# A change to a kernel

A Trainium2 kernel in Tile. Each change is traced through the code before it is run; then its result is given, and at the end why.

## The kernel

This version passes the check below. Parts that the changes do not touch are left out, as marked.

~~~python
import math
from contextlib import ExitStack
import numpy as np
import concourse.bass as bass
import concourse.bacc as bacc
import concourse.tile as tile
from concourse import mybir
from concourse.bass_utils import run_bass_kernel_spmd
from concourse.masks import make_identity
from concourse._compat import with_exitstack
F32 = mybir.dt.float32
I32 = mybir.dt.int32
U32 = mybir.dt.uint32
F32R = mybir.dt.float32r
BF16 = mybir.dt.bfloat16
AF = mybir.ActivationFunctionType
ALU = mybir.AluOpType
AX = mybir.AxisListType
PSUM = bass.MemoryType.PSUM
P = 128
T = 256
H = 16
D = 8
BT = 4
BLK = BT * P
E0, FF = 8, 512
E1 = 15
HID = 384
GRP = 4
EPS = 1e-5
NEG = -1e30
ROWS = ("b_v0", "b_c", "gamma", "beta", "b_v3", "b_proj", "b_router", "b_r2")
def head_of(m, j):
    return 8 * (m // 2) + 2 * j + m % 2
PERM = np.array([D * head_of(m, j) + d for m in range(4) for j in range(4) for d in range(D)])
def tables(nb):
# ... lines 37 to 46 left out
    which, sign = (p % D) % (D // 2), np.where(p % D < D // 2, f(1), f(-1))
    t["turn"] = (np.cos(ang2).astype(f)[:, which] + np.sin(ang2).astype(f)[:, which] * sign).T
    shift = np.stack([-((inner == 2 * m) | (inner == 2 * m + 1)).astype(f) for m in range(4)], 1)
    own = {"shift": np.repeat(shift[:, :, None], P, 2)}
# ... lines 51 to 59 left out
    own["fixed"] = np.broadcast_to(np.tile(fixed.reshape(1, 1, P), (1, 2, 1)), (P, 2, P))
# ... lines 61 to 63 left out
    t["place"] = p[:, None].astype(f)
    t["tiles"] = np.broadcast_to(np.arange(64, dtype=f), (P, 64))
    t["upper"] = (p[:, None] < p[None, :]).astype(f)
    t["pick8"] = np.broadcast_to(np.arange(E0, 0, -1, dtype=f), (P, E0))
    t["pick15"] = np.broadcast_to(np.arange(E1, 0, -1, dtype=f), (P, E1))
    at, n = {}, 0
    for k, v in t.items():
        at[k] = (n, n + v.shape[1])
        n += v.shape[1]
    return np.ascontiguousarray(np.concatenate(list(t.values()), 1), dtype=f), at, own
@with_exitstack
def four_layers(ctx: ExitStack, tc: tile.TileContext, a: dict, out: bass.AP, at: dict):
    nc = tc.nc
    V, S, G, PE = nc.vector, nc.scalar, nc.gpsimd, nc.tensor
    N = a["x"].shape[0]
    NT = N // P
    NBLK = N // BLK
    CAP = max(math.ceil(N * 2 * 1.25 / E0), 1)
    const = ctx.enter_context(tc.tile_pool(name="const", bufs=1))
    wts = ctx.enter_context(tc.tile_pool(name="wts", bufs=1))
    work = ctx.enter_context(tc.tile_pool(name="work", bufs=2))
    small = ctx.enter_context(tc.tile_pool(name="small", bufs=3))
    ps = ctx.enter_context(tc.tile_pool(name="ps", bufs=1, space=PSUM))
    dram = ctx.enter_context(tc.tile_pool(name="dram", bufs=2, space=bass.MemoryType.DRAM))
    def two_banks(name):
        return ps.tile([P, 2, BLK], F32, tag="s", bufs=3, name=name)
    def one_bank(name):
        return ps.tile([P, BLK], F32, tag="o", bufs=1, name=name)
    def av_bank(name):
        return ps.tile([P, BLK], F32, tag="av", bufs=1, name=name)
    xb = [const.tile([P, BT, P], F32, tag=f"x{i}", name=f"x{i}") for i in range(NBLK)]
    def load_x(i):
        nc.sync.dma_start(
            xb[i], a["x"][i * BLK : (i + 1) * BLK, :].rearrange("(t p) d -> p t d", p=P)
        )
    def load(name, shape=None, src=None, dtype=F32, tag=None):
        src = a[name] if src is None else src
        t = wts.tile(list(shape or src.shape), dtype, tag=tag or name, name=name)
        nc.sync.dma_start(t, src)
        return t
    for i in range(NBLK):
        load_x(i)
    tab = load("tables")
    def c(name):
        return tab[:, at[name][0] : at[name][1]]
    cols = load("cols")
    rows_w = a["rows"].shape[1]
    rows_t = load("rows", (P, rows_w), a["rows"].partition_broadcast(P))
    row = {}
    n = 0
# ... lines 114 to 128 left out
    ident = const.tile([P, P], F32, tag="ident", name="ident")
    make_identity(nc, ident)
    ones = const.tile([P, P], F32, tag="ones", name="ones")
    V.memset(ones, 1.0)
    vaug = []
    for i in range(2):
        t = const.tile([P, BT, H // 2, 48], F32, tag=f"vaug{i}", name=f"vaug{i}")
# ... lines 136 to 140 left out
    for i in range(2):
        t = const.tile([P, 2, P], F32, tag=f"maxs{i}", name=f"maxs{i}")
        nc.sync.dma_start(t, a["fixed"])
        maxs.append(t)
    def rounded(name):
        raw = work.tile(list(a[name].shape), F32, tag="e", bufs=4, name=f"{name}_raw")
        nc.sync.dma_start(raw, a[name])
        t = const.tile(list(a[name].shape), F32R, tag=name, name=name)
        G.tensor_copy(t, raw)
        return t
    shift, shift3, slopes = rounded("shift"), rounded("shift3"), rounded("slopes")
    half = {}
    for name in ("ident", "later", "laterT"):
        src = ident
        if name in a:
            src = work.tile([P, P], F32, tag="e", bufs=4, name=f"{name}_raw")
            nc.sync.dma_start(src, a[name])
        half[name] = const.tile([P, P], BF16, tag=f"{name}16", name=f"{name}16")
        G.tensor_copy(half[name], src)
    def inverse_root(var, n, name):
        def thin(tag, dtype=F32):
            return small.tile([P, n], dtype, tag=tag, bufs=2, name=f"{tag}_{name}")
# ... lines 163 to 166 left out
        for _ in range(3):
# ... lines 168 to 171 left out
        return y
    def normalize(srcs, dst_of, name):
        n = len(srcs) * BT
        mv = small.tile([P, n, 2], F32, tag="mv", name=f"mv_{name}")
        for i, src in enumerate(srcs):
            st = small.tile([P, BT, 6], F32, tag="bnst", name=f"bnst_{name}_{i}")
            for t in range(BT):
                V.bn_stats(st[:, t, :], src[:, t, :])
                V.bn_aggr(mv[:, i * BT + t, :], st[:, t, :])
        rs = inverse_root(mv[:, :, 1], n, name)
        for i, src in enumerate(srcs):
            dst = dst_of(i)
            for t in range(BT):
                k = i * BT + t
                V.tensor_scalar(
                    dst[:, t, :], src[:, t, :], mv[:, k, 0:1], rs[:, k : k + 1], ALU.subtract, ALU.mult
                )
    xn, xT = {}, {}
    def transposed(l, i):
        tr = one_bank(f"trx{l}_{i}_{nc.next_id()}")
        for t in range(BT):
            PE.transpose(tr[:, t * P : (t + 1) * P], xn[l, i][:, t, :], ident)
        tag, bufs = ("xT", 2) if l % 2 == 0 else ("xTo", 2)
        xT[l, i] = work.tile([P, BLK], F32, tag=tag, bufs=bufs, name=f"xT{l}_{i}_{nc.next_id()}")
        S.copy(xT[l, i], tr)
    def pre_norm(l, i):
        tag, bufs = ("xn", NBLK) if l < 3 else ("xno", 1)
        xn[l, i] = work.tile([P, BT, P], F32, tag=tag, bufs=bufs, name=f"xn{l}_{i}")
        normalize([xb[i]], lambda k: xn[l, i], f"{l}_{i}")
        transposed(l, i)
    def route(l, n, ne, k, logits, bias, pick, gates, chosen=None):
        nm = f"{l}_{n}_{nc.next_id()}"
        all_ = work.tile([P, 2, 2 * n * ne], F32, tag="e", bufs=4, name=f"all_{nm}") if l == 0 else None
        def wide(tag):
            if all_ is None:
                return small.tile([P, n, ne], F32, tag=tag, bufs=1, name=f"{tag}_{nm}")
            k = ("lg", "pr", "cur", "sel").index(tag)
            return all_.rearrange("p a (b n e) -> p (a b) n e", b=2, e=ne)[:, k]
        def thin(tag):
            return small.tile([P, n], F32, tag=tag, bufs=2, name=f"{tag}_{nm}")
        def over(x):
            return x.unsqueeze(2).to_broadcast([P, n, ne])
        def along(x):
            return x.unsqueeze(1).to_broadcast([P, n, ne])
        lg = wide("lg")
        if bias is None:
            V.tensor_copy(lg, logits)
        else:
            V.tensor_tensor(lg, logits, along(bias), ALU.add)
        mx = thin("mx")
        V.tensor_reduce(mx, lg, AX.X, ALU.max)
        V.tensor_tensor(lg, lg, over(mx), ALU.subtract)
        S.activation(lg, lg, AF.Exp)
        sm = thin("sm")
        V.tensor_reduce(sm, lg, AX.X, ALU.add)
# ... lines 227 to 231 left out
        for i in range(k):
            mx = thin("mx")
            V.tensor_reduce(mx, cur, AX.X, ALU.max)
            key = wide("lg")
            V.tensor_tensor(key, cur, over(mx), ALU.is_equal)
            V.tensor_tensor(key, key, along(pick), ALU.mult)
            mk = thin("mk")
            V.tensor_reduce(mk, key, AX.X, ALU.max)
            hot = wide("hot") if chosen is None else chosen[i]
            V.tensor_tensor(hot, key, over(mk), ALU.is_equal)
            if i < k - 1:
                nxt = wide("cur") if i == 0 else cur
# ... lines 244 to 251 left out
    def capacity(g):
        def wide(name):
            return work.tile([P, E0, NT], F32, tag="cap", bufs=3, name=name)
        def over(x):
            return x.unsqueeze(2).to_broadcast([P, E0, NT])
        def total(x, name):
            part = small.tile([P, E0], F32, tag="cap_part", name=f"part_{name}")
            V.tensor_reduce(part, x, AX.X, ALU.add)
            tot = one_bank(f"tot_{name}")
            PE.matmul(tot[:, :E0], ones, part, start=True, stop=True)
            return tot[:, :E0]
        thr = const.tile([P, E0], I32, tag="cap_thr", name="cap_thr")
        V.memset(thr, 0)
        cmp = wide("cap_cmp")
        for bit in range(29, -1, -1):
            cand = small.tile([P, E0], I32, tag="cap_cand", name=f"cand{bit}")
# ... lines 268 to 270 left out
            hit = small.tile([P, E0], I32, tag="cap_hit", name=f"hit{bit}")
# ... lines 272 to 275 left out
        above = wide("cap_above")
        V.tensor_tensor(above, g, tf, ALU.is_gt)
        V.tensor_tensor(cmp, g, tf, ALU.is_equal)
        room = const.tile([P, E0], F32, tag="cap_room", name="cap_room")
        V.tensor_scalar(room, total(above, "above"), -1.0, float(CAP), ALU.mult, ALU.add)
        run, _ = ranks(cmp, E0, NT, "cap")
# ... lines 282 to 285 left out
    def ranks(m, ne, n, name):
# ... lines 287 to 290 left out
        keep = work.tile([P, ne, n], F32, tag="pick", bufs=1, name=f"keep_{name}")
        V.memset(keep, 1.0)
        V.memset(keep[:, :, 0:1], 0.0)
        run = work.tile([P, ne, n], F32, tag="rank", bufs=1, name=f"rank_{name}")
        runf = run.rearrange("p e t -> p (e t)")
        V.tensor_tensor_scan(runf, keep.rearrange("p e t -> p (e t)"), sums[:, :w], 0.0, ALU.mult, ALU.add)
        counts = small.tile([P, ne], F32, tag="counts", bufs=2, name=f"counts_{name}")
# ... lines 298 to 303 left out
    def per_choice(hot, x, ne, n, name):
        t = work.tile([P, n, ne], F32, tag="pick", bufs=1, name=f"pick_{name}")
        V.tensor_tensor(t, hot, x.rearrange("p e t -> p t e"), ALU.mult)
        got = small.tile([P, n], F32, tag="picked", bufs=6, name=f"picked_{name}")
        V.tensor_reduce(got, t, AX.X, ALU.add)
        return got
    def indices(n, tag, name, bufs):
        return small.tile([P, n], U32, tag=tag, bufs=bufs, name=name)
    def scatter(rows, idx, l, blks, name):
        for n, i in enumerate(blks):
            for t in range(BT):
                k = n * BT + t
                yield 1.5
                x = G.indirect_dma_start(
                    out=rows[:, :], out_offset=bass.IndirectOffsetOnAxis(ap=idx[:, k : k + 1], axis=0),
                    in_=xn[l, i][:, t, :], in_offset=None, bounds_check=rows.shape[0] - 1, oob_is_err=False,
                )
                tc.add_to_no_dep_group(name, x.ins)
                tc.declare_no_dep(x.ins, group=name, reason="no row is written twice")
    def slots(name, rows, result, at_tile, w, nf, w1s, w2s, bias):
        one = len(w1s) == 1
        xs = work.tile([P, BT, P], F32, tag="xs", bufs=2, name=f"xs_{name}")
        view = lambda d: d[at_tile * P : (at_tile + w) * P, :].rearrange("(t p) d -> p t d", p=P)
        nc.sync.dma_start(xs[:, :w, :], view(rows))
        tr = one_bank(f"trs_{name}")
        for t in range(w):
            PE.transpose(tr[:, t * P : (t + 1) * P], xs[:, t, :], ident)
        xg = work.tile([P, BLK], F32, tag="xg", bufs=2, name=f"xg_{name}")
        S.copy(xg[:, : w * P], tr[:, : w * P])
        yield 0.2 * w
        if one:
            hs = []
            for f in range(0, nf, 2):
# ... lines 337 to 342 left out
                h = work.tile([P, 2, BLK], F32, tag="hT", bufs=3, name=f"h_{name}_{f}")
                S.activation(h[:, :, : w * P], ph[:, :, : w * P], AF.Relu)
                hs.append(h)
                yield 0.45 * w
            part = lambda t, f: hs[f // 2][:, f % 2, t * P : (t + 1) * P]
        else:
            ph = two_banks(f"ph_{name}")
            h = work.tile([P, 2, BLK], F32, tag="hT", bufs=3, name=f"h_{name}")
            at_ = lambda x, c: x[:, c // BT, c % BT * P : (c % BT + 1) * P]
            for t in range(w):
                for f in range(nf):
                    PE.matmul(
                        at_(ph, t * nf + f), w1s[t][:, f * P : (f + 1) * P], xg[:, t * P : (t + 1) * P],
                        start=True, stop=True,
                    )
            for t in range(w):
                for f in range(nf):
                    S.activation(at_(h, t * nf + f), at_(ph, t * nf + f), AF.Relu, bias=bias[t][:, f : f + 1])
            yield 0.25 * w * nf
            part = lambda t, f: at_(h, t * nf + f)
        po = one_bank(f"po_{name}")
        for t in range(w):
# ... lines 365 to 369 left out
        ys = work.tile([P, BT, P], F32, tag="ys", bufs=2, name=f"ys_{name}")
        S.copy(ys[:, :w, :].rearrange("p t d -> p (t d)"), po[:, : w * P])
        nc.sync.dma_start(view(result), ys[:, :w, :])
        yield 0.22 * w * nf
    def combine(i, result, choices, name):
        for t in range(BT):
            for k, (idx, gate) in enumerate(choices(t)):
                y = work.tile([P, P], F32, tag="yg", bufs=4, name=f"yg_{name}_{t}{k}")
                G.indirect_dma_start(
                    out=y, out_offset=None, in_=result[:, :],
                    in_offset=bass.IndirectOffsetOnAxis(ap=idx, axis=0),
                )
                V.scalar_tensor_tensor(xb[i][:, t, :], y, gate, xb[i][:, t, :], ALU.mult, ALU.add)
            yield 1.5
    def spread(l, i, src, name, inner):
        mem = dram.tile([P, 2, 2, BLK], F32, tag=name, name=f"{name}m_{l}_{i}")
        for rep in range(2):
            nc.sync.dma_start(mem[:, rep, :, :] if inner else mem[:, :, rep, :], src.bitcast(F32))
        return mem.rearrange("(m d) a b t -> (d a b) m t", m=4)
    def fetch(l, b, h):
        got = []
        for name, rows in zip("qk", qk[l, b // 2]):
            dst = work.tile([P, 2, T], F32R, tag=f"{name}x", bufs=5, name=f"{name}x_{l}_{b}{h}")
            at_ = b % 2 * T
            nc.sync.dma_start(dst.bitcast(F32), rows[:, 2 * h : 2 * h + 2, at_ : at_ + T])
            got.append(dst)
        fetched[l, b, h] = got
        yield 0
    def halves(l, i, s):
        return work.tile([P, 2, BLK], F32R, tag="half", bufs=1, name=f"half{s}_{l}_{i}")
    def queries_keys(l, i):
        got = []
        for s in range(2):
            x = halves(l, i, s)
            if l == 0:
                parts = []
                pqs = two_banks(f"pq{s}_{l}_{i}")
                for k, ang in enumerate(("cos", "sin")):
                    pq = pqs[:, k, :]
                    PE.matmul(
                        pq, wa0[:, (2 * s + k) * P : (2 * s + k + 1) * P], xT[l, i], start=True, stop=True
                    )
                    u = work.tile([P, BLK], F32, tag="blk", bufs=4, name=f"rope{s}{k}_{i}")
                    V.scalar_tensor_tensor(
                        u.rearrange("p (b t) -> p b t", t=T),
                        pq.rearrange("p (b t) -> p b t", t=T),
                        cols[:, 2 * s + k : 2 * s + k + 1],
                        c(ang).unsqueeze(1).to_broadcast([P, BLK // T, T]),
                        ALU.add,
# ... lines 419 to 422 left out
                f = work.tile([P, BLK], F32, tag="blk", bufs=4, name=f"rope2{s}_{i}")
                G.tensor_tensor(f, parts[0], parts[1], ALU.add)
                S.copy(x[:, 0, :], f)
                G.tensor_tensor(x[:, 1, :], f, x[:, 0, :].bitcast(F32), ALU.subtract)
            else:
                w = wa2 if l == 2 else wa3
                pq = one_bank(f"pq{s}_{l}_{i}")
                PE.matmul(pq, w[:, s * P : (s + 1) * P], xT[l, i], start=True, stop=True)
                for b in range(BLK // T):
                    k = slice(b * T, (b + 1) * T)
                    if l == 2:
                        turn = c("turn")[:, i * (BLK // T) + b : i * (BLK // T) + b + 1]
                        S.activation(x[:, 0, k], pq[:, k], AF.Copy, scale=turn)
                        V.scalar_tensor_tensor(
                            x[:, 1, k], pq[:, k], turn, x[:, 0, k].bitcast(F32), ALU.mult, ALU.subtract
                        )
                if l == 3:
# ... lines 440 to 443 left out
                    )
            got.append(spread(l, i, x, "qk"[s], s == 1))
            yield 2
        qk[l, i] = got
    def values(l, i):
        w = {0: wa0[:, 4 * P : 5 * P], 2: wa2[:, 2 * P : 3 * P], 3: wa3[:, 2 * P : 3 * P]}[l]
        pv = one_bank(f"pv{l}_{i}")
        for t in range(BT):
            PE.matmul(pv[:, t * P : (t + 1) * P], xT[l, i][:, t * P : (t + 1) * P], w, start=True, stop=True)
        va = vaug[i % 2]
        for k in range(2):
            src = pv.rearrange("p (t h k d) -> p t h k d", t=BT, k=2, d=D)[:, :, :, k, :]
            dst = va[:, :, :, 32 * k : 32 * k + D]
            if l == 2:
                V.tensor_copy(dst, src)
            else:
                b = row[f"b_v{l}"].rearrange("p (h k d) -> p h k d", k=2, d=D)[:, :, k, :]
                V.tensor_tensor(dst, src, b.unsqueeze(1).to_broadcast([P, BT, H // 2, D]), ALU.add)
        vals[l, i] = va
        yield 2
    scale = 1.0 / math.sqrt(D)
    def hide_later(s, which):
        PE.matmul(
            s.rearrange("p (g k) -> p g k", g=2)[:, :, 0:P],
            half["ident"], half[which].unsqueeze(1).to_broadcast([P, 2, P]), start=False, stop=True,
        )
    qk, vals, fetched, tops, products = {}, {}, {}, {}, {}
    def strip(j):
        return slice(32 * j, 32 * j + 32)
    def front(l, b, h):
# ... lines 474 to 476 left out
        if h == 0:
            tops[l, b] = small.tile([P, 4, 4, 2], F32, tag="mraw", bufs=2, name=f"mraw_{nm}")
        mraw = tops[l, b]
        for g in range(2):
            m = 2 * h + g
            s1 = [two_banks(f"s1_{nm}_{m}{u}") for u in range(2)]
            for q in range(2):
                for j in range(4):
                    lo = q * P if causal else q * T
                    w = P if causal and q == 0 else T
                    PE.matmul(
                        s1[j // 2][:, j % 2, lo : lo + w], qx[strip(j), g, q * P : (q + 1) * P],
                        kx[strip(j), g, :w], start=not causal or q == 0, stop=not causal,
                    )
            if causal:
# ... lines 492 to 499 left out
            for u in range(2):
                to = mraw[:, m, 2 * u : 2 * u + 2, :]
                if causal:
                    for q, (lo, hi) in enumerate(((0, P), (P, P + T))):
                        V.tensor_reduce(to[:, :, q], s1[u][:, :, lo:hi], AX.X, ALU.max)
                else:
                    V.tensor_reduce(to, s1[u].rearrange("p j (q k) -> p j q k", q=2), AX.X, ALU.max)
            yield 2.5
        if h == 0:
# ... lines 509 to 512 left out
        for q in range(2):
            V.tensor_copy(parts[:, q, :, 0:8:2].bitcast(F32R), raw[:, q])
            V.tensor_tensor(parts[:, q, :, 1:8:2], raw[:, q], parts[:, q, :, 0:8:2], ALU.subtract)
        tr = one_bank(f"trm_{nm}")
        for q in range(2):
            PE.transpose(tr[:, q * P : (q + 1) * P], mx[:, q, :], ident)
        top = tops[l, b] = work.tile([P, T], F32R, tag="top", name=f"top_{nm}")
        S.copy(top, tr[:, :T])
        yield 1
    def back(l, b, h):
# ... lines 523 to 532 left out
        def times_values(m):
            half, slot = divmod(m, 2)
            for k in range(2):
                w0 = P if causal and k else 0
                for j in range(4):
                    PE.matmul(
                        av[32 * j : 32 * j + 32, half * T + w0 : (half + 1) * T],
                        va[:, 2 * bb + k, 4 * half + j, 16 * slot : 16 * slot + 32],
                        es[m][j // 2][:, j % 2, k * T : k * T + T - w0],
                        start=k == 0 and slot == 0, stop=k == 1 and slot == 1,
                    )
        for g in range(2):
            m = 2 * h + g
            s2 = [two_banks(f"s2_{nm}_{m}{u}") for u in range(2)]
            for k in range(2):
                lo, hi = k * T, w if k else T
                for j in range(4):
                    PE.matmul(
                        s2[j // 2][:, j % 2, lo:hi], kx[strip(j), g, k * P : (k + 1) * P],
                        qx[strip(j), g, T - (hi - lo) : T], start=k == 0, stop=False,
                    )
            if causal:
                for k in range(2):
                    lo, hi = k * T, w if k else T
                    for j in range(4):
                        PE.matmul(
                            s2[j // 2][:, j % 2, lo:hi], shift3[strip(j), m, k * P : (k + 1) * P],
                            top[strip(j), T - (hi - lo) :], start=False, stop=False,
                        )
                for j in range(4):
                    hide_later(s2[j // 2][:, j % 2, :], "laterT")
            else:
                for j in range(4):
                    PE.matmul(
                        s2[j // 2][:, j % 2, :].rearrange("p (k q) -> p k q", k=2), shift[strip(j), m, :],
                        top[strip(j), :].unsqueeze(1).to_broadcast([32, 2, T]), start=False, stop=True,
                    )
            es[m] = []
            for u in range(2):
                e = work.tile([P, 2, 2 * T], F32, tag="e", bufs=4, name=f"e_{nm}_{m}{u}")
                S.activation(e[:, :, :w], s2[u][:, :, :w], AF.Exp, scale=scale)
                es[m].append(e)
            yield 2
            if g:
                times_values(m - 1)
                yield 0.5
        times_values(2 * h + 1)
        yield 0.5
        if h == 0:
            return
        avs = work.tile([P, 2 * T], F32, tag="avs", bufs=1, name=f"avs_{nm}")
        S.copy(avs, av)
        tr = av_bank(f"tra_{nm}")
        for half in range(2):
            for q in range(2):
                PE.transpose(
                    tr[:, (2 * q + half) * P : (2 * q + half + 1) * P],
                    avs[:, half * T + q * P : half * T + (q + 1) * P], ident,
                )
        t4 = tr.rearrange("p (g s r) -> p g s r", s=2, r=16)
        rc = small.tile([P, 16, 2, 1], F32, tag="rc", name=f"rc_{nm}")
        V.reciprocal(rc, t4[:, :, :, D : D + 1])
        y = work.tile([P, 2, P], F32, tag="y", name=f"y_{nm}")
        V.tensor_tensor(
            y.rearrange("p q (g s d) -> p (q g) s d", s=2, d=D), t4[:, :, :, 0:D],
            rc.to_broadcast([P, 16, 2, D]), ALU.mult,
        )
        xs = xb[i][:, 2 * bb : 2 * bb + 2, :]
        if not causal:
            V.tensor_tensor(xs, xs, y, ALU.add)
        else:
            tr = av_bank(f"try_{nm}")
            for q in range(2):
                PE.transpose(tr[:, q * P : (q + 1) * P], y[:, q, :], ident)
            yT = work.tile([P, T], F32, tag="yT", bufs=1, name=f"yT_{nm}")
            S.copy(yT, tr[:, :T])
            po = av_bank(f"poy_{nm}")
            for q in range(2):
# ... lines 611 to 613 left out
    def hide_later(s, which):
        PE.matmul(
            s.rearrange("p (g k) -> p g k", g=2)[:, :, 0:P],
            half["ident"], half[which].unsqueeze(1).to_broadcast([P, 2, P]), start=False, stop=True,
        )
    def logits_of(l, i, w, ne, po, at_tile):
        for t in range(BT):
            k = at_tile + t
            PE.matmul(po[:, k * ne : (k + 1) * ne], xT[l, i][:, t * P : (t + 1) * P], w, start=True, stop=True)
    def gates_T(l, i, g, ne):
        tr = one_bank(f"trg{l}_{i}")
        for t in range(BT):
            PE.transpose(tr[:ne, t * P : (t + 1) * P], g[:, t, :], ident)
        gT = work.tile([ne, BLK], F32, tag="gT", bufs=1, name=f"gT{l}_{i}")
        V.tensor_copy(gT, tr[:ne, :])
        return gT
    def add_rows(i, po):
        xf = xb[i].rearrange("p t d -> p (t d)")
        V.tensor_tensor(xf, xf, po, ALU.add)
    g0 = const.tile([P, E0, NT], F32, tag="g0", name="g0")
    chosen0 = [const.tile([P, NT, E0], BF16, tag=f"chosen{k}", name=f"chosen{k}") for k in range(2)]
    nothing = work.tile([P, P], F32, tag="ys", bufs=2, name="nothing")
    V.memset(nothing, 0.0)
    def empty(rows):
        n = rows.shape[0] // P
        nc.sync.dma_start(
            rows.rearrange("(t p) d -> p t d", p=P), nothing.unsqueeze(1).to_broadcast([P, n, P])
        )
    rows0 = dram.tile([E0 * CAP, P], F32, tag="rows0", bufs=1, name="rows0")
    result0 = dram.tile([E0 * CAP, P], F32, tag="result0", bufs=1, name="result0")
    empty(rows0)
    SORTED = {1: (E1, 3, 1), 2: (E0, 1, FF // P)}
    tiles, rows, results = {}, {}, {}
    for l, (ne, nk, _) in SORTED.items():
        tiles[l] = (GRP * BLK * nk - ne) // P + ne
        for g in range(NBLK // GRP):
            shape = [tiles[l] * P, P]
            rows[l, g] = dram.tile(shape, F32, tag=f"rows{l}{g}", bufs=1, name=f"rows{l}{g}")
            results[l, g] = dram.tile(shape, F32, tag=f"result{l}{g}", bufs=1, name=f"result{l}{g}")
            empty(rows[l, g])
    def route_0():
        lgs = work.tile([P, NT, E0], F32, tag="pick", bufs=1, name="lg0")
        for i in range(NBLK):
            pre_norm(0, i)
            lg = one_bank(f"lg0_{i}")
            logits_of(0, i, wr0, E0, lg, 0)
            V.tensor_copy(
                lgs[:, i * BT : (i + 1) * BT, :], lg[:, : BT * E0].rearrange("p (t e) -> p t e", e=E0)
            )
        route(
            0, NT, E0, 2, lgs, None, c("pick8"),
            g0.rearrange("p e t -> p t e"), chosen0,
        )
    taken0 = []
    def sort_0():
        yield from capacity(g0)
        m = work.tile([P, E0, NT], F32, tag="cap", bufs=3, name="kept0")
        V.tensor_scalar(m, g0, 0.0, None, ALU.is_gt)
        slot, _ = ranks(m, E0, NT, "l0")
# ... lines 673 to 675 left out
        for k in range(2):
            at_ = per_choice(chosen0[k], slot, E0, NT, f"slot{k}")
            kept = per_choice(chosen0[k], m, E0, NT, f"kept{k}")
            gate = small.tile([P, NT], F32, tag=f"gate{k}", bufs=1, name=f"gate{k}")
            V.tensor_copy(gate, per_choice(chosen0[k], g0, E0, NT, f"gate{k}"))
            V.tensor_tensor(at_, at_, kept, ALU.mult)
            back = indices(NT, f"back{k}", f"back{k}", 1)
            V.tensor_copy(back, at_)
            V.tensor_scalar(kept, kept, -float(E0 * CAP), float(E0 * CAP), ALU.mult, ALU.add)
            idx = indices(NT, f"to{k}", f"to{k}", 1)
            V.tensor_tensor(idx, at_, kept, ALU.add)
            to.append(idx)
            taken0.append((back, gate))
        yield 1
        for i in range(NBLK):
            for k in range(2):
                yield from scatter(rows0, to[k][:, i * BT : (i + 1) * BT], 0, [i], "to0")
    def expert_weights(name):
        return work.tile([P, 2 * FF + FF // P], F32, tag="we", bufs=3, name=name)
    def ffn_0():
        per = CAP // P
        for e in range(E0):
            w = expert_weights(f"we0_{e}")
            nc.sync.dma_start(w[:, : 2 * FF], a["experts_0"][e * P : (e + 1) * P, :])
            for t in range(0, per, BT):
                yield from slots(
                    f"0_{e}_{t}", rows0, result0, e * per + t, min(BT, per - t),
                    FF // P, [w[:, 0:FF]], [w[:, FF : 2 * FF]], None,
                )
    def combine_0(i):
        yield from combine(
            i, result0,
            lambda t: [(b[:, i * BT + t : i * BT + t + 1], g[:, i * BT + t : i * BT + t + 1]) for b, g in taken0],
            f"0_{i}",
        )
    lam = const.tile([P, 3], F32, tag="lam", name="lam")
    S.activation(lam[:, 0:1], cols[:, 6:7], AF.Exp, scale=-1.0)
    V.tensor_scalar(lam[:, 0:1], lam[:, 0:1], 1.0, None, ALU.add)
    V.reciprocal(lam[:, 0:1], lam[:, 0:1])
    V.tensor_scalar(lam[:, 1:2], lam[:, 0:1], -1.0, 1.0, ALU.mult, ALU.add)
    V.tensor_tensor(lam[:, 2:3], lam[:, 1:2], cols[:, 7:8], ALU.mult)
    gates, chosen, backs, ks, whose = {}, {}, {}, {}, {}
    def new_group(l, g):
        ne, nk, _ = SORTED[l]
        n = GRP * BT
        gates[l, g] = small.tile([P, n, ne], F32, tag=f"gates{l}", bufs=2, name=f"gates{l}_{g}")
        chosen[l, g] = [
            small.tile([P, n, ne], BF16, tag=f"hot{l}{k}", bufs=2, name=f"hot{l}{k}_{g}") for k in range(nk)
        ]
    def recurrence(i):
        pre_norm(1, i)
        lg = one_bank(f"lg1_{i}")
        logits_of(1, i, wr1, E1, lg, 0)
        at_ = i % GRP * BT
        if at_ == 0:
            new_group(1, i // GRP)
        own = gates[1, i // GRP][:, at_ : at_ + BT, :]
        route(
            1, BT, E1, 3, lg[:, : BT * E1].rearrange("p (t e) -> p t e", e=E1), row["b_router"],
            c("pick15"), own, [hot[:, at_ : at_ + BT, :] for hot in chosen[1, i // GRP]],
        )
        yield 3
        pb = one_bank(f"pb_{i}")
        PE.matmul(pb, wbc[:, 0:P], xT[1, i], start=True, stop=True)
        v = work.tile([P, BLK], F32, tag="blk", bufs=4, name=f"v1_{i}")
        S.activation(v, pb, AF.Identity, bias=lam[:, 2:3], scale=lam[:, 1:2])
        h = work.tile([P, BLK], F32, tag="blk", bufs=4, name=f"h1_{i}")
        for b in range(BLK // T):
# ... lines 744 to 752 left out
        z = work.tile([P, BT, P], F32, tag="blk", bufs=4, name=f"z_{i}")
        V.tensor_tensor(z, xn[1, i], po.rearrange("p (t d) -> p t d", t=BT), ALU.add)
        G.tensor_tensor(z, z, row["b_c"].unsqueeze(1).to_broadcast([P, BT, P]), ALU.add)
        yield 2
        normalize([z], lambda k: z, f"z_{i}")
        G.tensor_tensor(z, z, row["gamma"].unsqueeze(1).to_broadcast([P, BT, P]), ALU.mult)
        G.tensor_tensor(z, z, row["beta"].unsqueeze(1).to_broadcast([P, BT, P]), ALU.add)
        G.tensor_tensor(xb[i], xb[i], z, ALU.add)
        yield 1
    def shared_1(i):
        cw = small.tile([P, BT, E1 + 1], F32, tag="cw", bufs=2, name=f"cw_{i}")
# ... lines 764 to 766 left out
        ph = one_bank(f"ph1_{i}")
        PE.matmul(ph, sw[:, 0:P], xT[1, i], start=True, stop=True)
        h = work.tile([P, BLK], F32, tag="blk", bufs=4, name=f"h1s_{i}")
        S.activation(h, ph, AF.Relu, bias=cols[:, 8:9])
# ... lines 771 to 778 left out
    def prepare_2(k):
# ... lines 780 to 784 left out
        at_ = k % GRP * BT
# ... lines 786 to 788 left out
        route(
            2, BT, E0, 1, lg[:, : BT * E0].rearrange("p (t e) -> p t e", e=E0), row["b_r2"],
            c("pick8"), g, [hot[:, at_ : at_ + BT, :] for hot in chosen[2, k // GRP]],
        )
        yield 2
# ... lines 794 to 800 left out
    def sort(l, g):
        ne, nk, _ = SORTED[l]
# ... lines 803 to 805 left out
        m = work.tile([P, ne, n], F32, tag="cap", bufs=3, name=f"m_{nm}")
        flip = lambda x: x.rearrange("p t e -> p e t")
        V.tensor_copy(m, flip(hots[0]))
        for hot in hots[1:]:
            V.tensor_tensor(m, m, flip(hot), ALU.add)
        slot, counts = ranks(m, ne, n, nm)
        def per_expert(tag, dtype=F32):
            return small.tile([P, ne], dtype, tag=tag, bufs=2, name=f"{tag}_{nm}")
# ... lines 814 to 821 left out
        yield 2
        backs[l, g], ks[l, g] = [], []
        for k, hot in enumerate(hots):
            back = indices(n, f"back{l}{k}", f"back{k}_{nm}", 2)
            V.tensor_copy(back, per_choice(hot, slot, ne, n, f"s{k}_{nm}"))
            gate = small.tile([P, n], F32, tag=f"gate{l}{k}", bufs=2, name=f"gate{k}_{nm}")
            V.tensor_copy(gate, per_choice(hot, flip(gates[l, g]), ne, n, f"g{k}_{nm}"))
            backs[l, g].append(back)
            ks[l, g].append((back, gate))
        nt = tiles[l]
        past = work.tile([P, nt, ne], BF16, tag="pick", bufs=1, name=f"past_{nm}")
        V.tensor_tensor(
            past, c("tiles")[:, :nt].unsqueeze(2).to_broadcast([P, nt, ne]),
            ends.unsqueeze(1).to_broadcast([P, nt, ne]), ALU.is_ge,
        )
        of = small.tile([P, nt], F32, tag=f"of{l}", bufs=1, name=f"of_{nm}")
        V.tensor_reduce(of, past, AX.X, ALU.add)
        V.tensor_scalar(of, of, float(ne - 1), float(P), ALU.min, ALU.mult)
        whose[l, g] = indices(nt, f"whose{l}", f"whose_{nm}", 2)
        V.tensor_scalar(whose[l, g], of, c("place"), None, ALU.add)
        yield 2
        for j in range(GRP):
            for back in backs[l, g]:
                yield from scatter(
                    rows[l, g], back[:, j * BT : (j + 1) * BT], l, [g * GRP + j], f"to{l}{g}"
                )
    def sorted_experts(l, g):
        _, _, nf = SORTED[l]
# ... lines 850 to 853 left out
        for j in range(0, tiles[l], at_once):
            n = min(at_once, tiles[l] - j)
            ws = []
            for k in range(n):
# ... lines 858 to 867 left out
            yield from slots(
                f"{l}_{g}_{j}", rows[l, g], results[l, g], j, n, nf, [w[:, 0:each] for w in ws],
                [w[:, each : 2 * each] for w in ws], [w[:, 2 * each :] for w in ws],
            )
    def combine_sorted(l, i):
        g, at_ = i // GRP, i % GRP * BT
        yield from combine(
            i, results[l, g],
            lambda t: [(b[:, at_ + t : at_ + t + 1], w[:, at_ + t : at_ + t + 1]) for b, w in ks[l, g]],
            f"{l}_{i}",
        )
    w3 = {}
    def weights_3():
        w3[0] = wts.tile([P, 3, HID], F32, tag="w3", name="w3")
        for k in range(3):
            raw = work.tile([P, HID], I32, tag="blk", bufs=4, name=f"w3i{k}")
            nc.sync.dma_start(raw, a["ffn_3"][:, k * HID : (k + 1) * HID])
            V.tensor_scalar(w3[0][:, k, :], raw, float(np.float32(1.0 / 127.0)), None, ALU.mult)
    nh = HID // P
    def prepare_3(k):
        pre_norm(3, k)
        yield 2
        yield from queries_keys(3, k)
    def ffn_3(i):
        hs = wts.tile([P, nh, BLK], F32, tag="h3", name=f"h3_{i}")
        for f in range(nh):
            s = slice(f * P, (f + 1) * P)
            pp = two_banks(f"pp_{i}_{f}")
            pg, pu = pp[:, 0, :], pp[:, 1, :]
            PE.matmul(pg, w3[0][:, 0, s], xT[3, i], start=True, stop=True)
            PE.matmul(pu, w3[0][:, 1, s], xT[3, i], start=True, stop=True)
            t = work.tile([P, BLK], F32, tag="blk", bufs=4, name=f"t3_{i}_{f}")
            S.activation(t, pg, AF.Tanh, scale=0.5)
            V.scalar_tensor_tensor(t, t, 1.0, pg, ALU.add, ALU.mult)
            V.tensor_tensor(hs[:, f, :], pu, t, ALU.mult)
# ... lines 903 to 910 left out
        yield 2
    done = set()
    def prepare_0(k):
        transposed(0, k)
        yield 1
        yield from queries_keys(0, k)
    def values_of(l, k):
        yield from values(l, k)
        if l == 3:
            G.tensor_tensor(
                xb[k], xb[k], row["b_proj"].unsqueeze(1).to_broadcast([P, BT, P]), ALU.add
            )
    def finish(k):
        nc.sync.dma_start(
            out[k * BLK : (k + 1) * BLK, :].rearrange("(t p) d -> p t d", p=P), xb[k]
        )
        yield 0
    def weights():
        weights_3()
        yield 0
    blocks = range(NBLK)
    of = lambda g: range(g * GRP, (g + 1) * GRP)
    lanes_of = {}
    def task(lane, name, steps, *needs):
        lanes_of.setdefault(lane, []).append((name, steps, [n for n in needs if n]))
    heads = [(l, b) for l in (0, 2, 3) for b in range(N // T)]
    attended = lambda l, k: [("back", l, 2 * k, 1), ("back", l, 2 * k + 1, 1)]
    whole = lambda l, k: attended(l, k) + [("combine", l, k)]
    for n, (l, b) in enumerate(heads):
        k = b // 2
        for h in range(2):
            old = 2 * n + h - 5
            freed = ("back", *heads[old // 2], old % 2) if old >= 0 else None
            task("fetch", ("fetch", l, b, h), fetch(l, b, h), ("qk", l, k), freed)
            task(
                "front", ("front", l, b, h), front(l, b, h), ("fetch", l, b, h),
                ("back", *heads[n - 2], 1) if n >= 2 else None,
            )
            task("back", ("back", l, b, h), back(l, b, h), ("front", l, b, 1), ("values", l, k))
        if b % 2 == 0:
            task(
                "values", ("values", l, k), values_of(l, k), ("qk", l, k),
                ("back", *heads[n - 3], 1) if n >= 4 else None,
            )
            then = [("fetch", *heads[n - 3], 1), ("values", heads[n - 4][0], heads[n - 4][1] // 2)] if n >= 4 else []
            if l == 0:
                task("prep", ("qk", 0, k), prepare_0(k), *then)
            elif l == 2:
                task("prep2", ("qk", 2, k), prepare_2(k), ("combine", 1, k), ("shared", 1, k), ("sort", 1, k // GRP), *then)
            else:
                task(
                    "prep3", ("qk", 3, k), prepare_3(k), *whole(2, k), ("weights", 3, 0), *then,
                    ("feed", 3, k - 2) if k > 1 else ("shared", 1, NBLK - 1),
                )
    for k in blocks:
        task("prep", ("recur", 1, k), recurrence(k), *whole(0, k), ("shared", 1, k - 2) if k > 1 else None)
        task("shared", ("shared", 1, k), shared_1(k), ("recur", 1, k))
        task("feed3", ("feed", 3, k), ffn_3(k), ("qk", 3, k))
        task("feed3", ("finish", 3, k), finish(k), *attended(3, k))
    task("feed", ("sort", 0, 0), sort_0(), ("route", 0, 0))
    task("feed", ("feed", 0, 0), ffn_0())
    for k in blocks:
        task("feed", ("combine", 0, k), combine_0(k))
    for l in (1, 2):
        for g in range(NBLK // GRP):
            name = ("recur", 1) if l == 1 else ("qk", 2)
            task("sort", ("sort", l, g), sort(l, g), *[(*name, k) for k in of(g)])
            task("feed", ("feed", l, g), sorted_experts(l, g), ("sort", l, g))
            for k in of(g):
                task("feed", ("combine", l, k), combine_sorted(l, k))
    task("prep3", ("weights", 3, 0), weights(), ("shared", 1, 0))
    lanes_of["prep3"].insert(0, lanes_of["prep3"].pop())
    route_0()
    done.add(("route", 0, 0))
    lanes = [[0.0, lane] for lane in lanes_of.values()]
    while any(lane for _, lane in lanes):
        ready = [x for x in lanes if x[1] and all(d in done for d in x[1][0][2])]
        assert ready, [x[1][0] for x in lanes if x[1]]
        now = min(x[0] for x in ready)
        for x in lanes:
            if x not in ready:
                x[0] = max(x[0], now)
        x = min(ready, key=lambda x: x[0])
        name, steps, _ = x[1][0]
        try:
            x[0] += next(steps)
        except StopIteration:
            done.add(name)
            x[1].pop(0)
def expert_rows(w1, w2, b1=None):
    e, d, f = w1.shape
    got = [w1, w2.reshape(e, f // P, P, d).transpose(0, 2, 1, 3).reshape(e, P, f)]
    if b1 is not None:
        got.append(b1.reshape(e, f // P, P).transpose(0, 2, 1))
    return np.concatenate(got, 2).reshape(e * P, -1)
def layout(i):
    cat, asc = np.concatenate, np.ascontiguousarray
    nb = i["L0_attn_x"].shape[0]
    swap = np.arange(P) ^ 1
    w, b = i["L0_attn_W_qkv"], i["L0_attn_b_qkv"]
    q, k, v = w[:P][PERM], w[P : 2 * P][PERM], w[2 * P :]
    bq, bk, bv = b[:P][PERM], b[P : 2 * P][PERM], b[2 * P :]
    w3, b3 = i["L3_attn_W_attn"], i["L3_attn_b_attn"]
    a = {
        "x": i["L0_attn_x"].reshape(nb * T, P),
        "tables": tables(nb)[0],
        **tables(nb)[2],
        "cols": np.stack(
            [bq, bq[swap], bk, bk[swap], b3[:P][PERM], b3[P : 2 * P][PERM], i["L1_attn_log_lambda_raw"],
             i["L1_attn_bb"], i["L1_ffn_sb1"]], 1,
        ),
        "rows": cat(
            [bv, i["L1_attn_bc"], i["L1_attn_gamma"], i["L1_attn_beta"], b3[2 * P :], i["L3_attn_b_proj"],
             i["L1_ffn_router_b"], i["L2_ffn_br"]]
# ... lines 1025 to 1045 left out
def kernel(**inputs):
# ... lines 1047 to 1050 left out
    for name, x in layout(inputs).items():
        arrays[f"in_{name}"] = x
        args[name] = nc.dram_tensor(f"in_{name}", x.shape, mybir.dt.from_np(x.dtype), kind="ExternalInput").ap()
    out = nc.dram_tensor("out_0", (shape[0] * T, P), F32, kind="ExternalOutput").ap()
# ... lines 1055 to 1059 left out
~~~

## The check

Each version is built for the chip and then run in the instruction-level simulator with its race detector on. The run must end, and the outputs must be finite and agree with the reference within bounds. A version can fail by a data race, a semaphore race, a deadlock, NaN or inf, wrong values, a read of memory that it has not written, or a refusal by the build. The simulator fills memory that was never written with NaN and refuses most reads of bytes that still belong to an earlier tile. Tile gives a tile its slot at its first write; tiles of one tag take their slots in the order in which the code first writes them, while other ready work may be reordered; a deadlock over slots is found when the kernel is built.

## Change 1, to the kernel above

~~~diff
--- before.py
+++ after.py
@@ -982,21 +982,31 @@
     lanes_of["prep3"].insert(0, lanes_of["prep3"].pop())
     route_0()
     done.add(("route", 0, 0))
-    lanes = [[0.0, lane] for lane in lanes_of.values()]
-    while any(lane for _, lane in lanes):
-        ready = [x for x in lanes if x[1] and all(d in done for d in x[1][0][2])]
-        assert ready, [x[1][0] for x in lanes if x[1]]
-        now = min(x[0] for x in ready)
-        for x in lanes:
-            if x not in ready:
-                x[0] = max(x[0], now)
-        x = min(ready, key=lambda x: x[0])
-        name, steps, _ = x[1][0]
-        try:
-            x[0] += next(steps)
-        except StopIteration:
-            done.add(name)
-            x[1].pop(0)
+    tasks = {name: steps for lane in lanes_of.values() for name, steps, _ in lane}
+    order = []
+    G0, G1 = of(0), of(1)
+    def attend(l, ks):
+        got = []
+        for k in ks:
+            got += [("qk", l, k), ("values", l, k)]
+            for b in (2 * k, 2 * k + 1):
+                for h in range(2):
+                    got += [("fetch", l, b, h), ("front", l, b, h)]
+                for h in range(2):
+                    got += [("back", l, b, h)]
+        return got
+    order += [("sort", 0, 0)] + attend(0, G0) + [("feed", 0, 0)] + [("combine", 0, k) for k in blocks]
+    rec = lambda ks, g: [x for k in ks for x in (("recur", 1, k), ("shared", 1, k))] + [("sort", 1, g), ("feed", 1, g)] + [("combine", 1, k) for k in ks]
+    f2 = lambda ks, g: [("sort", 2, g), ("feed", 2, g)] + [("combine", 2, k) for k in ks]
+    order += rec(G0, 0) + attend(0, G1) + attend(2, G0) + f2(G0, 0) + rec(G1, 1) + attend(2, G1) + f2(G1, 1)
+    order += [("weights", 3, 0)]
+    for g in (G0, G1):
+        order += attend(3, g) + [("feed", 3, k) for k in g] + [("finish", 3, k) for k in g]
+    assert len(set(order)) == len(order)
+    for n in order:
+        for _ in tasks.pop(n):
+            pass
+    assert not tasks, list(tasks)
 def expert_rows(w1, w2, b1=None):
     e, d, f = w1.shape
     got = [w1, w2.reshape(e, f // P, P, d).transpose(0, 2, 1, 3).reshape(e, P, f)]
~~~

### Trace

1. The diff, hunk by hunk. There is one hunk, inside `four_layers`, after `done.add(("route", 0, 0))`.
 - Removed: the lane loop. It issued one step of a ready generator at a time and admitted a task only when `all(d in done for d in x[1][0][2])`.
 - Added: `tasks`, a dict from name to generator. The third tuple member, the needs list, is discarded (`for name, steps, _ in lane`).
 - Added: `attend`, `rec` and `f2`, which build name lists, and `order`, which joins them.
 - Added: a loop that runs every generator to its end in `order`.
 - No shape, tag, `bufs` count, operand or index changes. What moves is the code order of nearly everything after `route_0()`, and so the order of first writes in tags such as `xn`, `s`, `o`, `blk`, `cap`, `pick`.

2. Do the two asserts hold? `of(0)` is 0..3 and `of(1)` is 4..7. Two groups mean `NBLK` 8, which agrees with `range(NBLK // GRP)` giving two groups; the input shape itself is not printed. `attend` is called for l = 0, 2, 3 on both groups and covers `qk`, `values`, `fetch`, `front` and `back`. `rec` covers `recur`, `shared`, `sort 1`, `feed 1` and `combine 1`; `f2` covers the layer 2 counterparts. `sort 0`, `feed 0`, `combine 0`, `weights`, `feed 3` and `finish` appear once each. With 8 blocks `order` has no duplicate and `tasks` empties.

3. Is a Python dict entry read before it is written? `front(l, b, h)` follows `fetch(l, b, h)`. Both fronts of a b precede both backs, so `tops[l, b]` holds the final `top` when `back` starts. `values` follows `qk`, so `xT[l, i]` exists. `sort 1, 0` follows `recur` 0..3, which fill `gates[1, 0]` and `chosen[1, 0]`. `w3[0]` is set by `weights`, before the first `feed 3`. These are in order; some bodies are partly left out (`front`, `back`, `recurrence`, `prepare_2`, `sort`).

4. `combine 0` for blocks 4..7 now comes before `attend(0, G1)`. Does the attention then see a changed input? `prepare_0` calls `transposed(0, k)`, which reads `xn[0, k]`, normalized back in `route_0`, and then `queries_keys(0, k)`. Attention's end is an add into `xb[i]`, and `combine` is also an add into `xb[i]`. The sum commutes, and the old needs, `whole(0, k)`, left these two unordered as well. Values are unaffected.

5. Tag `xn`, 8 slots. `route_0` writes `xn0_0`..`xn0_7`. `xn1_0`..`xn1_3` come in `rec(G0, 0)` and need four slots back. Readers of `xn[0, 0..3]` are the transposes in `route_0`, the scatters in `sort_0` and `transposed(0, k)` in `attend(0, G0)`, all issued earlier. `xn[0, 4..7]` stay live until `attend(0, G1)`, and no further `xn` tile is wanted until then. `xn2_0`..`xn2_3` come in `attend(2, G0)`, after `attend(0, G1)` has ended those four and `sort(1, 0)` has issued the scatters of `xn[1, 0..3]`. `xn1_4`.. and `xn2_4`.. follow alike. The printed readers leave this tag with room at each point.

6. Tag `xT`, 2 slots, even layers. In `attend`, `qk` writes `xT[l, k]`, and `queries_keys` and `values` read it before the next k. At most one is held at the next first write. Closed by `("qk", l, k), ("values", l, k)` at the head of each k.

7. DRAM tiles of `spread`, 2 per name: both fetches of both b of block k follow `qk` of k and precede `qk` of k+1. `qx`/`kx`, 5 slots: fetch h=0, front, fetch h=1, front, then the backs; only two are live per b. Tag `e`, 4 slots: `back` writes two per m, and `times_values(m - 1)` reads after the second m is written, so four are live and then drain. Nothing in these waits on a later reader.

8. Tag `xTo`, 2 slots, odd layers. Layer 1: `recur k` writes `xT[1, k]` and `shared k` reads it directly after. At most one is outstanding, so `xT[1, 7]` is finished with before layer 3.

9. Layer 3 in the same tag. `prepare_3(k)` calls `pre_norm(3, k)`, which calls `transposed(3, k)`, where `tag, bufs = ("xT", 2) if l % 2 == 0 else ("xTo", 2)` gives `xTo`. Printed readers of `xT[3, k]`: `queries_keys` (`PE.matmul(pq, w[...], xT[l, i], ...)`), `values`, and also `ffn_3`: `PE.matmul(pg, w3[0][:, 0, s], xT[3, i], start=True, stop=True)` and the `pu` line. The new order for a group is `attend(3, g) + [("feed", 3, k) for k in g] + ...`, so all four `qk` tasks precede the first `feed`.
 - k=0: `xT[3,0]` takes one slot; a reader in `ffn_3(0)` is still to come.
 - k=1: `xT[3,1]` takes the other; a reader in `ffn_3(1)` is to come.
 - k=2: `S.copy(xT[3, 2], tr)` needs a slot. Neither is free until `ffn_3(0)` or `ffn_3(1)` has run its matmuls.
 - The removed needs list carried precisely this: `("feed", 3, k - 2) if k > 1`. The new loop ignores it.

10. Can the scheduler escape by running `ffn_3(0)` early? Its first matmul writes `pp`, from `two_banks`, tag `s`, 3 slots. In code order the `s` tiles before `pp_0_0` include the `s1` and `s2` tiles of layer 3, b = 4..7. First writes in one tag keep code order, so `pp_0_0` is written only after `s1` of b=4 has been. That `s1` is `PE.matmul(s1[...], qx[...], kx[...])`; its operands come through `fetch` from `spread` of `queries_keys(3, 2)`, which reads `xT[3, 2]`. So `xT[3,2]` waits for the release of `xT[3,0]` or `xT[3,1]`. That release waits for `pp_0_0` or `pp_1_0`, those wait for `s1` of b=4, and it waits for `xT[3,2]`. The cycle is closed on printed lines alone and does not depend on timing.

11. Remaining places, briefly. `xno` has 1 slot, and its printed accesses are the normalize writes and the transposes of the same k, so it does not hang by itself. `h3` is written only in `ffn_3`, sequentially. `weights_3` takes three `blk` tiles, each read at once. Dropping the needs list creates no data race in Tile, since dependencies follow tile accesses; it matters for slots only.

12. Weighing. Layers 0, 1 and 2 trace cleanly in the printed parts. The `xTo` ring of two against four live `xT[3, k]` is certain on every schedule and is met while slots are being assigned, before anything can be simulated. The forecast is a deadlock over slots at build time, at the first write of `xT[3, 2]`.

Verdict before the run: it deadlocks (chance of passing: 3 in 100).

### Result

The version deadlocked.

~~~text
DeadlockException: Deadlock detected!
Tile xT3_2_15711_15712 (needed by I-15713, InstTensorCopy from kernel.py::196) is waiting for a slot of tag 'xTo' of pool 'work' (bufs=2); all of that tag's slots are held by xT3_0_14461_14462, xT3_1_15086_15087.
Tile xn3_4_17069 (needed by I-17099, InstTensorScalarPtr from kernel.py::186) is waiting for a slot of tag 'xno' of pool 'work' (bufs=1); all of that tag's slots are held by xn3_3_16296.
Tile mv_3_7_18945 (needed by I-18948, InstBNStatsAggregate from kernel.py::180) is waiting for a slot of tag 'mv' of pool 'small' (bufs=3); all of that tag's slots are held by mv_3_4_17070, mv_3_5_17695, mv_3_6_18320.
Tile ny_3_6_18332 (needed by I-18336, InstTensorScalarPtr from kernel.py::166) is waiting for a slot of tag 'ny' of pool 'small' (bufs=2); all of that tag's slots are held by ny_3_4_17082, ny_3_5_17707.
If the tiles on a line above must be live at the same time, raise bufs= for their tag or give some of them another tag.
  line 1065, in kernel: with tile.TileContext(nc) as tc:
~~~

## Trying a fix

Steps 9 and 10 found this: `xT3_2` waits for tag `xTo`, bufs=2, held by `xT3_0` and `xT3_1`, whose last readers in `ffn_3` come later. The `xno`, `mv` and `ny` lines concern later tiles of the same layer, blocks 3 to 7, queued behind it.

~~~diff
--- before.py
+++ after.py
@@ -1001,6 +1001,6 @@
     order += rec(G0, 0) + attend(0, G1) + attend(2, G0) + f2(G0, 0) + rec(G1, 1) + attend(2, G1) + f2(G1, 1)
     order += [("weights", 3, 0)]
-    for g in (G0, G1):
-        order += attend(3, g) + [("feed", 3, k) for k in g] + [("finish", 3, k) for k in g]
+    for k in blocks:
+        order += attend(3, [k]) + [("feed", 3, k), ("finish", 3, k)]
     assert len(set(order)) == len(order)
     for n in order:
~~~

Each `ffn_3(k)` now precedes `qk` of block k+1, so one `xT[3, k]` at most is outstanding at the next first write in `xTo`. Each `finish` still follows both attentions and the feed of its block. The names stay complete and unique. Layers 0 to 2 have no line in the message. The remaining risk is a fault in the left-out bodies or one seen only in simulation; it looks small. Chance of passing: 89 in 100.

The patched version passed the check.

The run confirms that the build gets past the slots of `xTo` and that the outputs agree with the reference; the patched version was not run on a chip. The patch cures the fault with `bufs` unchanged. It gives up the grouping of layer 3, where four blocks' attention came before their feeds. The group order of layers 0 to 2 stays.

## Why change 1 failed

A tile keeps its slot until its last use, so in a fixed order the earlier tiles of a tag whose last use is still to come may number `bufs` or more at a first write only if one of those last uses can run ahead of that first write. That slots are taken at the first write, in code order, is the slot rule under "The check". Before the change, the needs list protected the lines: `("feed", 3, k - 2) if k > 1` let `prepare_3(k)` start only after the feed two blocks back had ended.

On a chip. The build stops while the instructions are being ordered, so no program exists and nothing reaches a chip.

The trace in hindsight. Steps 9 and 10 decided it, and they hold in what the case needs: the count against the slots, and the tag that keeps `ffn_3` from running early.

Step 11 is false in "it matters for slots only": the list also fixed which values a read sees, for example `*whole(2, k)` before `("qk", 3, k)`. The new order keeps that one by position, and so does the patched version.

The eight blocks of step 2 are confirmed by `mv_3_7`. Steps 3, 5 and 7 rest partly on left-out lines of `front`, `back`, `recurrence`, `prepare_2` and `sort`; the pass of the patched version bears out their outcome. Step 10 overstates with "closed on printed lines alone": lines 440 to 443 of `queries_keys`, between `pq` and `spread`, and the first lines of `front`, before `qx` and `kx` are used, are left out.

To carry over. When a change replaces a dependency-driven issue order with a fixed list, take each limit the dropped needs carried and count, per tag and at each first write, the earlier tiles whose last use is still to come, against `bufs`. Then check whether one of those last uses can run early or is held behind another tag's first-write order.
